# A change to a kernel

A Trainium2 kernel in raw Bass. Each change is traced through the code before it is run; then its result is given, and at the end why.

## The inputs

From the reference program:

~~~python
kernel_name = 'mk_xattn_ffn_d2_seqx_r4_a445f1'
~~~

The reference program's inputs, by name, type and shape:

~~~text
x: float32 [16, 128, 256]
ctx_1024: float32 [16, 128, 256]
mask_BxS2_if1: int32 [16, 128]
L0_xattn_igate_w: float32 [8, 768]
L0_xattn_igate_b: float32 [8]
L0_xattn_fgate_w: float32 [8, 768]
L0_xattn_fgate_b: float32 [8]
L0_xattn_ln_scale: float32 [256]
L0_ffn_w_gate: int32 [768, 256]
L0_ffn_w_up: int32 [768, 256]
L0_ffn_w_down: int32 [256, 768]
L1_xattn_W: float32 [256, 256]
L1_xattn_diagonal: float32 [256]
L1_ffn_w1_w: float32 [1024, 256]
L1_ffn_w1_s: float32 [1024]
L1_ffn_w2_w: float32 [1024, 256]
L1_ffn_w2_s: float32 [1024]
L1_ffn_h1_w: float32 [1024, 1024]
L1_ffn_h1_s: float32 [1024]
L1_ffn_h2_w: float32 [1024, 1024]
L1_ffn_h2_s: float32 [1024]
L1_ffn_w3_w: float32 [256, 1024]
L1_ffn_w3_s: float32 [256]
~~~

## The kernel

This version passes the check below. Parts that the changes do not touch are left out, as marked.

~~~python
from contextlib import ExitStack
import concourse.bass as bass
from concourse import mybir
from concourse.alu_op_type import AluOpType as ALU
ACT = mybir.ActivationFunctionType
F32 = mybir.dt.float32
F32R = mybir.dt.float32r
BF16 = mybir.dt.bfloat16
I32 = mybir.dt.int32
U16 = mybir.dt.uint16
AX = mybir.AxisListType
P = 128
NB, S, D = 16, 128, 256
NH, DH = 8, 32
KD = D // P
Q = 4
G = NB // Q
GT = Q * S
HB = 768
MB = HB // P
HD = 1024
MD = HD // P
VW = DH + 1
PVW = P
UN = 2 * Q
RA = 3 + 3 * Q
MOVES = 16 * 6
MASKED = 1e30
BIG = 3e38
SCALE_B = 1.0 / 127.0
RS_DH = float(DH) ** -0.5
NEG = -10000.0
EXP_ONLY, EXP_AND_LN, SILU = 0, 6, 18
EPS = 1e-6
CONSTS = 16 * 10
W_ALL = 2 * KD * HD + MD * D + 2 * MD * HD
SEC_W1, SEC_W2 = 0, KD * HD
SEC_W3 = 2 * KD * HD
SEC_H1 = SEC_W3 + MD * D
SEC_H2 = SEC_H1 + MD * HD
FLAG_BUFS = 4
FLAG_ITEMS = G * FLAG_BUFS
FLAG_W = W_ALL // FLAG_ITEMS
RING = 2
ITEMS_G = 3 * MD + 2
ROW = 4 * P
class Chain:
    def __init__(self, eng, sem, per, index):
        self.eng, self.sem, self.per, self.base, self.n = eng, sem, per, index * per, 0
    def step(self, ins):
        ins.then_inc(self.sem, 1)
        self.n += 1
    def settle(self):
        self.eng.wait_ge(self.sem, self.base + self.n)
    def settle_apart(self):
        self.settle()
        self.eng.sem_inc(self.sem, 1)
        self.n += 1
    def start_apart(self):
        self.eng.sem_inc(self.sem, 1)
        self.n += 1
    def end(self):
        assert self.n == self.per, (self.n, self.per)
def two_layers(nc, x_in, ctx_in, ctxT_in, mask_in, gw_in, gb_in, lns_in, l0gu_in, l0d_in, xaw_in, diag_in,
# ... lines 65 to 67 left out
    sizes = {F32: 4, F32R: 4, I32: 4, BF16: 2, U16: 2}
    def place(at, name, shape, dt):
        n = sizes[dt]
        for d in shape[1:]:
            n *= d
        t = nc.alloc_sbuf_tensor_at(name, shape, dt, offset=at[0])
        at[0] += (n + 31) // 32 * 32
        return t
    def sem(name):
        return es.enter_context(nc.semaphore(name))
    with es:
# ... lines 79 to 118 left out
        onec = place(base, "onec", [P, 1], F32)
# ... lines 120 to 144 left out
        V = V_row.rearrange("p u q (h w) -> p u q h w", w=VW)
# ... lines 146 to 153 left out
        d1 = [work]
        hA = place(d1, "hA", [P, 2, MD, GT], F32R)
        hBt = place(d1, "hBt", [P, 2, MD, GT], F32R)
        r2 = [max(r1[0], d1[0])]
        r2b = [r2[0] + MD * HD * 4]
        h1 = place([r2[0]], "h1", [P, MD, HD], F32R)
        h2 = place([r2b[0]], "h2", [P, MD, HD], F32R)
        a2 = [r2[0]]
        Qb = place(a2, "Qb", [P, 2, 2, KD, Q, S], F32R)
        kstA = place(a2, "kstA", [P, KD, GT], F32)
        Dt = place(a2, "Dt", [P, 2, Q, S], F32)
        Ct = place(a2, "Ct", [P, 2, Q, S], F32)
        gw = place(a2, "gw", [P, 2, 2 * KD, P], F32R)
        assert a2[0] <= r2b[0]
        a3 = [r2b[0]]
        Rr = place(a3, "Rr", [RA, 2, Q, 2, Q, S], BF16)
        Lr = place(a3, "Lr", [RA, 2, 2, Q, S], BF16)
        gsb = place(a3, "gsb", [2 * NH, GT], F32)
        NR = NH * Q
        gi = place(a3, "gi", [NR, S], F32)
        gf = place(a3, "gf", [NR, S], F32)
        gb = place(a3, "gb", [NR, 2], F32)
        fab = place(a3, "fab", [NR, S], F32)
        fmn = place(a3, "fmn", [NR, S], F32)
        fl = place(a3, "fl", [NR, S], F32)
        one_r = place(a3, "one_r", [NR, S], F32)
        cs = place(a3, "cs", [NR, S], F32)
        Z = place(a3, "Z", [NR, 2, S], F32)
        zr = place(a3, "zr", [NR, 2, S], F32)
        zp = place(a3, "zp", [NR, 3, 2, S], BF16)
        Er = place(a3, "Er", [NR, S], F32)
        b3 = [r2b[0]]
        hB = place(b3, "hB", [P, 2, MB, GT], F32R)
        silB = place(b3, "silB", [P, 2, GT], F32)
        hfB = place(b3, "hfB", [P, 2, GT], F32)
        assert a3[0] <= b3[0]
        ET = place(b3, "ET", [P, 2, NR], F32)
        assert b3[0] <= nc.sbuf_usable_end, b3[0]
        ps = es.enter_context(nc.psum_tensor("ps", [P, 8, GT], F32))
        TR, EX, QK, PV = 0, 2, 4, 6
        GB, UB, OB = 2, 4, 6
        PJ, SCB, ATB = 2, 4, 5
        names = """x_first x_second x_rest ident_ld gw_ld consts mask_ld mask_free hi_ld
            raw_here raw_seen hnm_ready hve_ready lns_ready gw_lo gw_cast const_set mv_ready rstd_ready xn_ready tr_done xhi_done xlo_done x_free
            khi_done klo_done gate_done gate_copied gate_moved ab_ready ln_ready ncs_ready er_ready z_ready
            z_moved er_turned et_ready expo_done d_ready qk_done c_ready pv_done pv_used hstat_ready hrs_ready
            flag_used flag_sums flag_tot flag_ready l0_lo gu_done silu_ready hf_ready hhi_ready hlo_ready
            down_done xA_done xB_done kr_done qr_done krc_done qrc_done sc_done sm_ready al_ready at_done at_ready
            av_done xC_done d_pre d_sil d_h32 d_hi d_lo d_act d_out xD_done
            qb0_set ndiag rrs_ready idb_ready dh_own ot_ready dve_prep dve_a2 dve_unit dve_b centred dve_d pool_own act_own out_done pe_own w_ld h1_ld h2_ld""".split()
        s = {n: sem(n) for n in names}
        qb_ld = [sem(f"qb_ld{i}") for i in range(2)]
        flag_ld = [sem(f"flag_ld{i}") for i in range(FLAG_BUFS)]
        ring_ld = [sem(f"ring_ld{i}") for i in range(RING)]
        ctxT_ld = [sem(f"ctxT_ld{i}") for i in range(2)]
        v_ld = [sem(f"v_ld{i}") for i in range(2)]
        Cts = (Ct, CtB)
        def out_slot(q):
            return ps[:, (OB, OB + 1, UB, UB + 1)[q], 0:D]
        def tr_bank(c):
            return ps[:, TR + c, :]
        def part_made(eng, part):
            if part < 2:
                eng.wait_ge(s["dve_a2"], (6, 8)[part])
            else:
                eng.wait_ge(s["z_ready"], 1)
        def move_rows(sp, u):
            for part in range(3):
                sp.dma_start(Rr[part:part + 1, u, :, :, :, :], zp[:, part, 0, :]).then_inc(s["z_moved"], 16)
                sp.dma_start(Lr[3 + part * Q:3 + part * Q + Q, u, :, :, :], zp[:, part, 1, :])\
                    .then_inc(s["z_moved"], 16)
        block = es.enter_context(nc.Block())
        @block.sync
        def _(sp):
            sp.dma_start(x[:, 0:Q, :], x_in[0:Q].rearrange("b s d -> s b d")).then_inc(s["x_first"], 16)
            sp.dma_start(graw[:, :, :], gw_in).then_inc(s["gw_ld"], 16)
            sp.dma_start(kstA[:, :, :], ctxT_in[:, :, 0:GT]).then_inc(ctxT_ld[0], 16)
            sp.dma_start(idf[:, :], ident_in).then_inc(s["ident_ld"], 16)
            sp.dma_start(gb[:, :], gb_in).then_inc(s["consts"], 16)
            for u in range(2):
                sp.dma_start(Rr[3:RA, u, :, :, :, :], ones_rows_in[3:RA]).then_inc(s["consts"], 16)
                sp.dma_start(Lr[0:3, u, :, :, :], ones_rows_in[0:3, 0]).then_inc(s["consts"], 16)
            sp.dma_start(tri[:, :, :], tri_in).then_inc(s["consts"], 16)
            sp.dma_start(x[:, Q:2 * Q, :], x_in[Q:2 * Q].rearrange("b s d -> s b d")).then_inc(s["x_second"], 16)
            sp.dma_start(lns[:, :], lns_in.partition_broadcast(P)).then_inc(s["consts"], 16)
            sp.dma_start(s3[:, :], s3_in.partition_broadcast(P)).then_inc(s["consts"], 16)
            sp.dma_start(scol[:, :, :], s_cols_in).then_inc(s["consts"], 16)
            sp.dma_start(diag[:, :], diag_in).then_inc(s["consts"], 16)
            sp.wait_ge(s["klo_done"], 1)
            sp.dma_start(kstA[:, :, :], ctxT_in[:, :, GT:2 * GT]).then_inc(ctxT_ld[1], 16)
            def values(g, u):
                for q in range(Q):
                    sp.dma_start(V[:, u, q, 0:NH, 0:DH],
                                 ctx_in[Q * g + q].rearrange("t (h d) -> t h d", d=DH)).then_inc(v_ld[u], 16)
            def queries_in(g, u, q):
                if q == 0:
                    sp.wait_ge(s["xlo_done"], KD * (g + 1))
                    sp.wait_ge(s["xhi_done"], KD * (g + 1))
                sp.wait_ge(s["qk_done"], UN * g + 2 * q + 2)
                for j in range(Q):
                    sp.dma_start(Qb[DH * j:DH * j + DH, q % 2, :, :, j, :].bitcast(F32),
                                 xT[DH * j:DH * j + DH, u, :, :, q * S:(q + 1) * S].bitcast(F32))\
                        .then_inc(qb_ld[q % 2], 16)
            def gates_in(g):
                sp.wait_ge(s["gate_copied"], g + 1)
                sp.dma_start(gi[:, :], gsb[0:NH, :].rearrange("h (q t) -> h q t", q=Q)).then_inc(s["gate_moved"], 16)
                sp.dma_start(gf[:, :], gsb[NH:2 * NH, :].rearrange("h (q t) -> h q t", q=Q))\
                    .then_inc(s["gate_moved"], 16)
            def lead_in(g, u):
                sp.wait_ge(s["z_ready"], g + 1)
                move_rows(sp, u)
                queries_in(g, u, 0)
                queries_in(g, u, 1)
            sp.wait_ge(s["const_set"], 2)
            sp.wait_ge(s["qb0_set"], 1)
            values(0, 0)
            sp.wait_ge(s["gate_copied"], 1)
            sp.dma_start(gi[:, :], gsb[0:NH, :].rearrange("h (q t) -> h q t", q=Q)).then_inc(s["gate_moved"], 16)
            queries_in(0, 0, 0)
            for g in range(2, G):
                sp.dma_start(x[:, Q * g:Q * g + Q, :], x_in[Q * g:Q * g + Q].rearrange("b s d -> s b d"))\
                    .then_inc(s["x_rest"], 16)
            for part in range(3):
                part_made(sp, part)
                sp.dma_start(Rr[part:part + 1, 0, :, :, :, :], zp[:, part, 0, :]).then_inc(s["z_moved"], 16)
            queries_in(0, 0, 1)
            with sp.Fori(0, 2) as i:
                for u in range(2):
                    g = 2 * i + u
                    gn = g + 1 if u == 0 else G // 2
                    with sp.If(i < 1):
                        sp.wait_ge(s["klo_done"], 2 + u)
                        sp.dma_start(kstA[:, :, :], ctxT_in[:, :, (2 + u) * GT:(3 + u) * GT])\
                            .then_inc(ctxT_ld[u], 16)
                    queries_in(g, u, 2)
                    def early():
                        gates_in(gn)
                        sp.wait_ge(s["pv_done"], Q * g + 2)
                        values(gn, 1 - u)
                    if u == 0:
                        early()
                    else:
# ... lines 296 to 331 left out
            def stores(g):
                for q in range(Q):
                    sp.wait_ge(s["xD_done"], Q + Q * g + q + 1)
                    sp.dma_start(out[Q * g + q], x[:, Q * g + q, :]).then_inc(s["out_done"], 16)
            with sp.If(fl_reg > 0):
                sp.wait_ge(s["w_ld"], 48)
                with sp.Fori(0, G) as g:
                    n = 0
                    def block_in(dst, src):
                        nonlocal n
                        if n < RING:
                            sp.wait_ge(s["d_out"], Q * g + 1)
                        else:
                            sp.wait_ge(s["d_pre"], 3 * MD * g + n - RING + 1)
                        sp.dma_start(dst, src).then_inc(ring_ld[n % RING], 16)
                        n += 1
# ... lines 348 to 358 left out
            with sp.Else():
                for g in range(G):
                    stores(g)
            sp.wait_ge(s["out_done"], 16 * NB)
        @block.gpsimd
        def _(pool):
            own = [0]
            def step(ins):
                ins.then_inc(s["pool_own"], 1)
                own[0] += 1
            def settle():
                pool.wait_ge(s["pool_own"], own[0])
            step(nc.gpsimd.memset(mhalf[:, :], -0.5))
            step(nc.gpsimd.memset(gw[:, :, :, :].bitcast(F32), 0.0))
            nc.gpsimd.memset(Qb[:, 0, :, :, :, :].bitcast(F32), 0.0).then_inc(s["qb0_set"], 1)
            nc.gpsimd.memset(V[:, :, :, :, :], 1.0).then_inc(s["const_set"], 1)
            def inv_root(n):
                pool.wait_ge(s["mv_ready"], n + 1)
                nc.gpsimd.tensor_tensor(rstd[:, :], ve[:, :], mhalf[:, :], ALU.pow).then_inc(s["rstd_ready"], 1)
            step(nc.gpsimd.memset(epsD[:, :], 1e-5 * D))
            settle()
            inv_root(0)
            pool.wait_ge(s["gw_ld"], 16)
            step(nc.gpsimd.tensor_tensor(gsum[:, :, :], graw[:, KD:2 * KD, :], graw[:, 2 * KD:3 * KD, :], ALU.add))
            settle()
            W = 2 * NH
            step(nc.gpsimd.tensor_copy(gw[:, 0, 0:KD, 0:W], graw[:, 0:KD, :]))
            step(nc.gpsimd.tensor_copy(gw[:, 0, KD:2 * KD, 0:W], gsum[:, :, :]))
            settle()
            nc.gpsimd.tensor_tensor(gw[:, 1, 0:KD, 0:W], graw[:, 0:KD, :], gw[:, 0, 0:KD, 0:W], ALU.subtract)\
                .then_inc(s["gw_lo"], 1)
            nc.gpsimd.tensor_tensor(gw[:, 1, KD:2 * KD, 0:W], gsum[:, :, :], gw[:, 0, KD:2 * KD, 0:W], ALU.subtract)\
                .then_inc(s["gw_lo"], 1)
            def k_lo(n, kst, u):
                pool.wait_ge(s["khi_done"], n + 1)
                nc.gpsimd.tensor_tensor(kT[:, u, 1, :, :], kst, kT[:, u, 0, :, :], ALU.subtract)\
                    .then_inc(s["klo_done"], 1)
            inv_root(1)
            pool.wait_ge(s["z_moved"], MOVES)
            def pieces(i, u):
                gu = (slice(None), bass.ds(i, 1), u)
                pool.dma_start(l0[:, bass.ds(i, 1), u, :], l0gu_in[gu]).then_inc(s["hi_ld"], 16)
                pool.dma_start(rawgu[:, bass.ds(i, 1), u, :], l0gu_in[gu]).then_inc(s["hi_ld"], 16)
                if u == 0:
                    pool.dma_start(xaw[:, 0, bass.ds(i, 1), :], xaw_in[:, bass.ds(i, 1), :]).then_inc(s["hi_ld"], 16)
                    pool.dma_start(rawx[:, bass.ds(i, 1), :], xaw_in[:, bass.ds(i, 1), :]).then_inc(s["hi_ld"], 16)
                else:
                    m = bass.ds(i * (MB // 2), MB // 2)
                    pool.dma_start(l0d[:, m, :], l0d_in[:, m, :]).then_inc(s["hi_ld"], 16)
                    pool.dma_start(rawd[:, bass.ds(i, 1), :, :].rearrange("p a m w -> p (a m) w"), l0d_in[:, m, :])\
                        .then_inc(s["hi_ld"], 16)
            pieces(0, 0)
            def lows(i):
                nc.gpsimd.tensor_tensor(xaw[:, 1, bass.ds(i, 1), :], rawx[:, bass.ds(i, 1), :],
                                        xaw[:, 0, bass.ds(i, 1), :], ALU.subtract).then_inc(s["l0_lo"], 1)
            def h_root(b, par):
                pool.wait_ge(s["hstat_ready"], b + 1)
                nc.gpsimd.tensor_tensor(hve[:, par:par + 1], hss[:, par:par + 1], epsD[:, 0:1], ALU.add)\
                    .then_inc(s["hve_ready"], 1)
                pool.wait_ge(s["hve_ready"], b + 1)
                nc.gpsimd.tensor_tensor(hrs[:, par:par + 1], hve[:, par:par + 1], mhalf[:, 0:1], ALU.pow)\
                    .then_inc(s["hrs_ready"], 1)
# ... lines 421 to 448 left out
            for k in range(MD):
                pool.dma_start(h1[:, k, :], w_all_in[:, SEC_H1 + k * HD:SEC_H1 + (k + 1) * HD])\
                    .then_inc(s["h1_ld"], 16)
            for g in range(G):
                if 1 <= g < 3:
# ... lines 454 to 459 left out
            pool.dma_start(w1[:, :, :], w_all_in[:, SEC_W1:SEC_W2].rearrange("p (k f) -> p k f", k=KD))\
                .then_inc(s["w_ld"], 16)
            pool.dma_start(w2[:, :, :], w_all_in[:, SEC_W2:SEC_W3].rearrange("p (k f) -> p k f", k=KD))\
                .then_inc(s["w_ld"], 16)
            pool.dma_start(w3[:, :, :], w_all_in[:, SEC_W3:SEC_H1].rearrange("p (k f) -> p k f", k=MD))\
                .then_inc(s["w_ld"], 16)
            with pool.Fori(0, 2) as i:
                for u in range(2):
# ... lines 468 to 470 left out
                    for c in range(MD // G):
                        k = g * (MD // G) + c
                        pool.dma_start(h2[:, bass.ds(k, 1), :], w_all_in[:, bass.ds(k * HD + SEC_H2, HD)])\
                            .then_inc(s["h2_ld"], 16)
                    if u == 0:
                        inv_root(2 * G + g + 2)
# ... lines 477 to 489 left out
        def _(pe):
# ... lines 491 to 495 left out
            def turn_x(n, first=False):
                pe.wait_ge(s["xn_ready"], n + 1)
                if not first:
                    pe.wait_ge(s["xlo_done"], KD * n)
                for c in range(KD):
                    for q in range(Q):
                        last = nc.tensor.transpose(ps[:, TR + c, q * S:(q + 1) * S], xn[:, q, c * P:(c + 1) * P],
                                                   idf[:, :])
                last.then_inc(s["tr_done"], 1)
            def three(o, lhs, rhs, first, last, wait_next=None):
                mm(o, lhs(0), rhs(0), start=first, stop=False)
                mm(o, lhs(0), rhs(1), start=False, stop=False)
                if wait_next:
                    wait_next()
                return mm(o, lhs(1), rhs(0), start=False, stop=last)
            def both(o, lhs, rhs, first, last):
                mm(o, lhs(0), rhs(0), start=first, stop=False)
                return mm(o, lhs(1), rhs(1), start=False, stop=last)
# ... lines 514 to 519 left out
                    if c == 0:
                        pe.wait_ge(s["xlo_done"], KD * (g + 1))
                    if c == KD:
                        pe.wait_ge(s["klo_done"], g + 1)
                    src = (lambda p, c=c: xT[:, u, p, c, :]) if c < KD else (lambda p, c=c: kT[:, u, p, c - KD, :])
                    last = three(bank, lambda p, c=c: gw[:, p, c, :], src, n == 0, n == 2 * KD - 1)
                last.then_inc(s["gate_done"], 1)
            def turn_e(g, bank=TR + 1):
                pe.wait_ge(s["er_ready"], g + 1)
                pe.sem_inc(s["pe_own"], 1)
                nc.tensor.transpose(ps[:, bank, 0:NR], Er[:, :], idf[0:NR, 0:NR]).then_inc(s["er_turned"], 1)
            def expo(g, u, k):
                q, quad = k // 2, k % 2
                n = UN * g + k
                if k == 0:
                    pe.wait_ge(s["z_moved"], MOVES * (g + 1))
                    pe.wait_ge(s["d_ready"], n + 1)
                mm(ps[:, EX + quad, :], Lr[:, u, quad, q, :], Rr[:, u, :, quad, q, :],
                   start=True, stop=False)
                mm(ps[:, EX + quad, :], idb[:, :], tri[:, :, :], start=False, stop=True)\
                    .then_inc(s["expo_done"], 1)
            def qk(g, u, k):
                q, quad = k // 2, k % 2
                n = UN * g + k
                if quad == 0:
                    pe.wait_ge(qb_ld[q % 2], 64 * (2 * g + q // 2 + 1))
                pe.wait_ge(s["c_ready"], n + 1)
                three(ps[:, QK + quad, :], lambda p: kT[:, u, p, quad, q * S:(q + 1) * S],
                      lambda p: Qb[:, q % 2, p, quad, :, :], True, True,
                      (lambda: pe.wait_ge(s["d_ready"], n + 2)) if quad == 0 else None).then_inc(s["qk_done"], 1)
            def pv(b, par, nth, q, next_unit=None):
# ... lines 551 to 562 left out
            def flag_total():
                pe.wait_ge(s["flag_sums"], 1)
                pe.wait_ge(s["xlo_done"], KD * (G + 1))
                mm(ps[0:1, TR, 0:1], fsum[:, 0:1], onec[:, :], start=True, stop=True).then_inc(s["flag_tot"], 1)
            def spin(n, a, b):
                for _ in range(n):
                    mm(ps[:, PV, :], a, b, start=True, stop=True)
            pe.wait_ge(s["qb0_set"], 1)
            spin(16, Qb[:, 0, 0, 0, 0, :], Qb[:, 0, 0, 1, :, :])
            pe.wait_ge(s["ident_ld"], 16)
            turn_x(0, True)
            pe.wait_ge(s["gw_lo"], 2)
            pe.wait_ge(s["idb_ready"], 1)
            gates(0, 0, ctx_first=True)
            spin(11, kT[:, 0, 0, 0, 0:P], kT[:, 0, 0, 1, :])
            turn_x(1)
            pe.wait_ge(s["gate_copied"], 1)
            pe.wait_ge(s["consts"], CONSTS)
            spin(10, kT[:, 0, 0, 0, 0:P], kT[:, 0, 0, 1, :])
            turn_e(0, PV + 1)
# ... lines 583 to 608 left out
                    def ahead():
                        pe.wait_ge(s["gate_copied"], gn + 1)
                        pe.wait_ge(s["et_ready"], gn + 1)
                        turn_x(g + 2 if u == 0 else 3)
# ... lines 613 to 616 left out
            def last_pv():
                pv(NB - 1, 1, 2, Q - 1)
                pe.wait_ge(s["d_ready"], UN * G + 2)
# ... lines 620 to 622 left out
            def rounds(loop, two):
                if loop:
                    with pe.Fori(0, 2) as i:
                        two(i)
                else:
                    for i in range(2):
                        two(i)
            def only_first(loop, i, f):
                if loop:
                    if_more(pe, i, f)
                elif i == 0:
                    f()
            def stage_b(general):
                def up_w(a, c, m):
                    at = slice(m * P, (m + 1) * P)
                    return rawgu[:, a, c, at] if general else l0[:, a, c, at]
                def down_w(k):
                    return rawd[:, k // (MB // 2), k % (MB // 2), :] if general else l0d[:, k, :]
                def seen(view):
                    return view.bitcast(F32) if general else view
                def two(i):
# ... lines 644 to 662 left out
                        def down(q, ks):
                            for k in ks:
                                if q == 0:
                                    pe.wait_ge(s["hlo_ready"], MB * g + k + 3)
                                last = both(out_slot(q),
                                            lambda p: seen(hB[:, p, k, q * S:(q + 1) * S]),
                                            lambda p: down_w(k), k == 0, k == MB - 1)
                            if k == MB - 1:
                                last.then_inc(s["down_done"], 1)
# ... lines 672 to 681 left out
            def keys(g, u):
                pe.wait_ge(s["klo_done"], G + g + 1)
                for m in range(KD):
                    pe.wait_ge(s["qrc_done"], KD * g + m + 1)
                    for c in range(KD):
                        last = three(ps[:, PJ + m, :], lambda p: xaw[:, p, c, m * P:(m + 1) * P],
                                     lambda p: kT[:, u, p, c, :], c == 0, c == KD - 1)
                    last.then_inc(s["kr_done"], 1)
            def queries(g, u):
                pe.wait_ge(s["xlo_done"], KD * (2 * G + g + 1))
                for m in range(KD):
                    pe.wait_ge(s["krc_done"], KD * g + m + 1)
                    for c in range(KD):
                        last = three(ps[:, PJ + m, :], lambda p: xaw[:, p, c, m * P:(m + 1) * P],
                                     lambda p: xT[:, u, p, c, :], c == 0, c == KD - 1)
                    last.then_inc(s["qr_done"], 1)
            def stage_c(loop):
# ... lines 699 to 702 left out
                def flag_total():
                    pe.wait_ge(s["flag_sums"], 2)
                    pe.wait_ge(s["at_ready"], 2)
                    mm(ps[0:1, ATB, 0:1], fsum[:, 1:2], onec[:, :], start=True, stop=True).then_inc(s["flag_tot"], 1)
                def two(i):
                    for u in range(2):
# ... lines 709 to 723 left out
            def scores(g):
                turn_x(2 * G + g + 1)
                pe.wait_ge(s["qrc_done"], KD * g + 2 * KD)
                pe.wait_ge(s["sm_ready"], Q * g + Q)
                for q in range(Q):
                    for c in range(KD):
                        last = mm(ps[:, SCB, q * S:(q + 1) * S], qr[:, c, q * S:(q + 1) * S],
                                  kr[:, c, q * S:(q + 1) * S], start=(c == 0), stop=(c == KD - 1))
                last.then_inc(s["sc_done"], 1)
            def turn_al(g):
                pe.wait_ge(s["at_ready"], g + 1)
                for q in range(Q):
                    pe.wait_ge(s["al_ready"], Q * g + q + 1)
                    last = nc.tensor.transpose(ps[:, ATB, q * S:(q + 1) * S], al[:, q, :], idf[:, :])
                last.then_inc(s["at_done"], 1)
            def weighted(g, u, nth):
                pe.wait_ge(s["at_ready"], g + 2)
                pe.wait_ge(v_ld[u], 16 * Q * nth)
                pe.wait_ge(s["xC_done"], Q * g + 2)
                for q in range(Q):
                    mm(ps[:, OB + q // 2, (q % 2) * D:(q % 2 + 1) * D].rearrange("p (h d) -> p h d", d=DH),
                       alT[:, q, :], V[:, u, q, 0:NH, 0:DH], start=True, stop=True).then_inc(s["av_done"], 1)
            def first_tile(w, bank, m, ks=range(KD)):
                for k in ks:
                    pe.wait_ge(s["xlo_done"], KD * 3 * G + k + 1)
                    last = wide(ps[:, bank + m, :], lambda k, p: w[:, k, m * P:(m + 1) * P],
                                lambda k, p: xT[:, 0, p, k, :], k, KD, False)
                return last
            def last_group_filled():
                pe.wait_ge(s["w_ld"], 48)
                for k in range(KD):
                    for m in range(2):
                        first_tile(w1, 2, m, (k,))
                pe.wait_ge(s["sm_ready"], Q * (G + 1))
                first_tile(w2, 4, 0).then_inc(s["d_pre"], 1)
                turn_al(G - 1)
                weighted(G - 1, 1, 4)
                first_tile(w2, 4, 1).then_inc(s["d_pre"], 1)
            def weights_here():
                pe.wait_ge(s["w_ld"], 48)
                pe.wait_ge(s["h1_ld"], 16 * MD)
                pe.wait_ge(s["h2_ld"], 16 * MD)
            def wide(o, lhs, rhs, k, n_k, general):
                for p in range(2):
                    a, b = lhs(k, p), rhs(k, p)
                    if general:
                        a, b = a.bitcast(F32), b.bitcast(F32)
                    last = mm(o, a, b, start=(k == 0 and p == 0), stop=(k == n_k - 1 and p == 1))
                return last
            def stage_d(general, filled=False):
                weights_here()
                rounds(general, lambda i: two_groups(general, i, filled))
# ... lines 776 to 781 left out
                        def block_wait():
                            if general:
                                pe.wait_ge(ring_ld[item % RING], 16 * ((ITEMS_G // RING) * g + item // RING + 1))
                        def block_free(last, name):
                            nonlocal item
                            last.then_inc(s[name], 1)
                            item += 1
# ... lines 789 to 837 left out
                        def out_part(q, ks):
                            for k in ks:
                                if q == 0:
                                    pe.wait_ge(s["d_lo"], d0 + 2 + 2 * MD + k + 1)
                                if general:
                                    rhs = lambda k, p: ring[:, (item + k // Q) % RING, 2 * (k % Q):2 * (k % Q) + 2, :]
                                else:
                                    rhs = lambda k, p: w3[:, k, :]
                                last = wide(out_slot(q), lambda k, p: src[:, p, k, q * S:(q + 1) * S],
                                            rhs, k, MD, general)
                            if k == MD - 1:
                                last.then_inc(s["d_out"], 1)
# ... lines 850 to 875 left out
        def _(act):
# ... lines 877 to 881 left out
            def x_hi(n, par):
                for c in range(KD):
                    act.wait_ge(s["tr_done"], n + 1)
                    fn(xT[:, par, 0, c, :], tr_bank(c), ACT.Copy).then_inc(s["xhi_done"], 1)
            def k_hi(nth, kst, par):
                act.wait_ge(ctxT_ld[par], 16 * nth)
                fn(kT[:, par, 0, :, :], kst, ACT.Copy).then_inc(s["khi_done"], 1)
            def head_stats(b, par):
                act.wait_ge(s["pv_used"], b + 2)
                flat = hm[:, par, :, :].rearrange("p h d -> p (h d)")
                fn(spill[:, :], flat, ACT.Copy, scale=-1.0 / D, accum_out=hnm[:, par:par + 1])\
                    .then_inc(s["hnm_ready"], 1)
                act.wait_ge(s["hnm_ready"], b + 1)
                fn(spill[:, :], flat, ACT.Square, bias=hnm[:, par:par + 1], accum_out=hss[:, par:par + 1])\
                    .then_inc(s["hstat_ready"], 1)
            def gate_copy(g, bank=TR):
                act.wait_ge(s["gate_done"], g + 1)
                fn(gsb[:, :], ps[0:2 * NH, bank, :], ACT.Copy).then_inc(s["gate_copied"], 1)
            def log_part(g):
                act.wait_ge(s["ab_ready"], g + 1)
                fn(fl[:, :], fab[:, :], ACT.Exp, scale=-1.0).then_inc(s["act_own"], 1)
                act.wait_ge(s["act_own"], g + 1)
                fn(fl[:, :], fl[:, :], ACT.Ln, bias=1.0).then_inc(s["ln_ready"], 1)
            def floor_part(g):
                act.wait_ge(s["ncs_ready"], g + 1)
                fn(Er[:, :], Er[:, :], ACT.Exp).then_inc(s["er_ready"], 1)
            def low_sum(view, to, name, over=None):
                low = view.bitcast(U16).rearrange("p (w a) -> p w a", a=2)[:, :, 0:1]
                fn((view if over is None else over).rearrange("p (w a) -> p w a", a=1), low, ACT.Copy, accum_out=to).then_inc(s[name], 1)
            def table_set(n):
                nc.scalar.add_instruction(mybir.InstLoadActFuncSet(name=nc.get_next_instruction_name(),
                                                                   engine=mybir.EngineType.Activation,
                                                                   act_func_set_id=n))
            def flag_sum():
                act.wait_ge(s["raw_seen"], G + G // 2)
                fn(facc[:, 0:2 * G], facc[:, 0:2 * G], ACT.Copy, accum_out=fsum[:, 0:1]).then_inc(s["flag_sums"], 1)
            table_set(EXP_AND_LN)
            k_hi(1, kstA[:, :, :], 0)
            x_hi(0, 0)
            gate_copy(0, QK)
            act.wait_ge(s["gate_copied"], 1)
            act.dma_start(gf[:, :], gsb[NH:2 * NH, :].rearrange("h (q t) -> h q t", q=Q)).then_inc(s["gate_moved"], 16)
            log_part(0)
            k_hi(1, kstA[:, :, :], 1)
            x_hi(1, 1)
            floor_part(0)
            for part in range(3):
                part_made(act, part)
                act.dma_start(Lr[3 + part * Q:3 + part * Q + Q, 0, :, :, :], zp[:, part, 1, :])\
                    .then_inc(s["z_moved"], 16)
            with act.Fori(0, 2) as i:
                for u in range(2):
                    g = 2 * i + u
                    gn = g + 1 if u == 0 else G // 2
                    more = (lambda f: f()) if u == 0 else (lambda f: if_more(act, i, f))
                    for k in range(UN):
# ... lines 938 to 940 left out
                        act.wait_ge(s["c_ready"], n + 1)
                        fn(Dt[:, quad, :, :], ps[:, EX + quad, :].rearrange("p (j t) -> p j t", j=Q), ACT.Exp,
                           scale=-1.0).then_inc(s["d_ready"], 1)
                        if k == 0:
                            if u == 0:
# ... lines 946 to 982 left out
            def look():
                n, m = seen[0], seen[0] % FLAG_BUFS
                act.wait_ge(flag_ld[m], 16 * (n // FLAG_BUFS + 1))
                low_sum(looked[m][:, :], facc[:, 2 * G + n:2 * G + n + 1], "flag_used")
                seen[0] += 1
            for g in range(G):
                for m in range(MB + 1):
# ... lines 990 to 995 left out
                    if m:
                        act.wait_ge(s["hf_ready"], n + 2)
                        fn(hB[:, 0, m - 1, :], hfB[:, (m - 1) % 2, :], ACT.Copy).then_inc(s["hhi_ready"], 1)
                    if g and m in (1, 3):
                        look()
# ... lines 1001 to 1009 left out
            act.wait_ge(s["flag_used"], FLAG_ITEMS + FLAG_BUFS)
            fn(facc[:, 2 * G:], facc[:, 2 * G:], ACT.Copy, accum_out=fsum[:, 1:2]).then_inc(s["flag_sums"], 1)
            def relu_keys(g):
                for m in range(KD):
                    act.wait_ge(s["kr_done"], KD * g + m + 1)
                    fn(kr[:, m, :], ps[:, PJ + m, :], ACT.Relu).then_inc(s["krc_done"], 1)
            table_set(EXP_ONLY)
            act.wait_ge(s["down_done"], NB)
# ... lines 1018 to 1031 left out
            with act.Fori(0, 2) as i:
                for u in range(2):
# ... lines 1034 to 1037 left out
                    for m in range(MD + 1):
# ... lines 1039 to 1043 left out
                        if m:
                            act.wait_ge(s["d_h32"], MD * g + m + 2)
                            if m == 1 and u == 0:
                                act.wait_ge(s["av_done"], NB + 2 * Q)
                            fn(dst[:, 0, m - 1, :], h32[:, (m - 1) % 2, :], ACT.Copy).then_inc(s["d_hi"], 1)
                    for idx in range(MD, 3 * MD):
                        m, L = idx % MD, idx // MD
# ... lines 1051 to 1061 left out
        def _(dve):
# ... lines 1063 to 1076 left out
            def x_stats(n, b0):
                ch = Chain(dve, s["dve_prep"], 2 * Q + 1, n)
                for q in range(Q):
                    ch.step(v.bn_stats(st6[:, q, :], x[:, b0 + q, :]))
                ch.settle_apart()
                for q in range(Q):
                    ch.step(v.bn_aggr(mv[:, q, :], st6[:, q, :]))
                ch.settle()
                ch.end()
                v.tensor_scalar(ve[:, :], mv[:, :, 1], 1e-5, None, ALU.add).then_inc(s["mv_ready"], 1)
            def x_norm(n, b0):
                dve.wait_ge(s["rstd_ready"], n + 1)
                for q in range(Q):
                    last = v.tensor_scalar(xn[:, q, :], x[:, b0 + q, :], mv[:, q, 0:1], rstd[:, q:q + 1],
                                           ALU.subtract, ALU.mult)
                last.then_inc(s["xn_ready"], 1)
            def x_lo(n, par):
                for c in range(KD):
                    dve.wait_ge(s["xhi_done"], KD * n + c + 1)
                    v.tensor_tensor(xT[:, par, 1, c, :], tr_bank(c), xT[:, par, 0, c, :], ALU.subtract)\
                        .then_inc(s["xlo_done"], 1)
            def k_lo(n, par):
                dve.wait_ge(s["khi_done"], n + 1)
                v.tensor_tensor(kT[:, par, 1, :, :], kstA[:, :, :], kT[:, par, 0, :, :], ALU.subtract)\
                    .then_inc(s["klo_done"], 1)
            A2 = 8
            def gate_a(g):
                dve.wait_ge(s["gate_moved"], 32 * (g + 1))
                ch = Chain(dve, s["dve_a2"], A2, g)
                ch.step(v.tensor_scalar(fmn[:, :], gf[:, :], gb[:, 1:2], None, ALU.add))
                ch.settle()
                v.scalar_tensor_tensor(out=fab[:, :], in0=fmn[:, :], scalar=-1.0, in1=fmn[:, :], op0=ALU.mult,
                                       op1=ALU.max).then_inc(s["ab_ready"], 1)
                return ch
# ... lines 1111 to 1124 left out
            def gate_c(g, ch):
                ch.step(v.tensor_copy(zp[:, 0, :, :], Z[:, :, :]))
                ch.settle()
                ch.step(v.tensor_tensor(zr[:, :, :], Z[:, :, :], zp[:, 0, :, :], ALU.subtract))
                ch.settle()
                ch.step(v.tensor_copy(zp[:, 1, :, :], zr[:, :, :]))
                ch.settle()
                v.tensor_tensor(zp[:, 2, :, :], zr[:, :, :], zp[:, 1, :, :], ALU.subtract).then_inc(s["z_ready"], 1)
                ch.end()
            def floor_copy(g, par, bank=TR + 1):
                dve.wait_ge(s["er_turned"], g + 1)
                v.tensor_scalar(ET[:, par, :], ps[:, bank, 0:NR], EPS, None, ALU.add).then_inc(s["et_ready"], 1)
            def weigh(g, k):
                n, q, quad = UN * g + k, k // 2, k % 2
                dve.wait_ge(s["d_ready"], n + 3)
                dve.wait_ge(s["qk_done"], n + 5)
                dve.wait_ge(s["pv_done"], Q * g + q + 1)
                v.scalar_tensor_tensor(out=Cts[q % 2][:, quad, :, :].rearrange("p j t -> p (j t)"),
                                       in0=ps[:, QK + quad, :], scalar=RS_DH,
                                       in1=Dt[:, quad, :, :].rearrange("p j t -> p (j t)"),
                                       op0=ALU.mult, op1=ALU.mult).then_inc(s["c_ready"], 1)
            def centre(b, par):
                h = hm[:, par, :, :].rearrange("p h d -> p (h d)")
                dve.wait_ge(s["lns_ready"], 1)
                dve.wait_ge(s["hrs_ready"], b + 1)
                v.scalar_tensor_tensor(out=h, in0=h, scalar=hnm[:, par:par + 1], in1=lns[:, :],
                                       op0=ALU.add, op1=ALU.mult).then_inc(s["centred"], 1)
            def add_on(b, par):
                dve.wait_ge(s["centred"], b + 1)
                v.scalar_tensor_tensor(out=x[:, b, :], in0=hm[:, par, :, :].rearrange("p h d -> p (h d)"),
                                       scalar=hrs[:, par:par + 1], in1=x[:, b, :],
                                       op0=ALU.mult, op1=ALU.add).then_inc(s["xA_done"], 1)
            def head_norm(b, q):
                centre(b, q % 2)
                add_on(b, q % 2)
            def finish(b, par, q, norm=False):
                if norm:
                    centre(b - 1, (q - 1) % 2)
                ch = Chain(dve, s["dve_unit"], 4, b)
                pvb = ps[:, PV:PV + 2, 0:Q * PVW].rearrange("p a (j w) -> p a j w", j=Q)
                floor = ET[:, par, :].rearrange("p (j a q) -> p a j q", a=2, q=Q)[:, :, :, q]
# ... lines 1166 to 1169 left out
                if norm:
                    add_on(b - 1, (q - 1) % 2)
                ch.settle()
                ch.step(v.tensor_tensor(den[:, 1, :, :], den[:, 0, :, :], den[:, 1, :, :], ALU.max))
                ch.settle()
                ch.step(v.reciprocal(den[:, 2, :, :], den[:, 1, :, :]))
                ch.settle()
                v.tensor_tensor(hm[:, q % 2, :, :].rearrange("p (a j) d -> p a j d", a=2), pvb[:, :, :, 0:DH],
                                den[:, 2, :, :].rearrange("p a (j o) -> p a j o", o=1).to_broadcast([P, 2, Q, DH]),
                                ALU.mult).then_inc(s["pv_used"], 1)
                ch.end()
            def flag_one():
                dve.wait_ge(s["flag_tot"], 1)
                v.tensor_scalar(fint[:, 0:1], ps[0:1, TR, 0:1], 0.0, None, ALU.is_gt).then_inc(s["flag_ready"], 1)
            v.memset(one_r[:, :], 1.0)
            v.memset(onec[:, :], 1.0)
            v.memset(facc[:, :], 0.0)
            v.memset(Qb[:, 1, :, :, :, :].bitcast(F32), 0.0).then_inc(s["const_set"], 1)
            dve.wait_ge(s["x_first"], 16)
            x_stats(0, 0)
            x_norm(0, 0)
            dve.wait_ge(s["ident_ld"], 16)
            v.tensor_copy(idb[:, :], idf[:, :]).then_inc(s["idb_ready"], 1)
            k_lo(0, 0)
            x_lo(0, 0)
            dve.wait_ge(s["x_second"], 16)
            x_stats(1, Q)
            x_norm(1, Q)
            dve.wait_ge(s["consts"], CONSTS)
            v.tensor_scalar(diag[:, :], diag[:, :], -1.0, None, ALU.mult).then_inc(s["ndiag"], 1)
            ch = gate_a(0)
            gate_b(0, ch)
# ... lines 1202 to 1221 left out
                            def close():
                                finish(last, 1 - u, Q - 1, norm=True)
# ... lines 1224 to 1286 left out
            dve.wait_ge(s["xB_done"], NB + Q)
            dve.wait_ge(s["ndiag"], 1)
            def mask(g):
                dve.wait_ge(s["mask_ld"], 16 * (g + 1))
                v.tensor_scalar(mf[:, :, :], mk[:, :, :], NEG, -NEG, ALU.mult, ALU.add).then_inc(s["mask_free"], 1)
            def add_values(g):
                dve.wait_ge(s["rrs_ready"], g + 1)
                for q in range(Q):
                    b = Q * g + q
                    if q % 2 == 0:
                        dve.wait_ge(s["av_done"], b + 2 * Q + 2)
                    v.scalar_tensor_tensor(out=x[:, b, :], in0=ps[:, OB + q // 2, (q % 2) * D:(q % 2 + 1) * D],
                                           scalar=rrs[:, q:q + 1],
                                           in1=x[:, b, :], op0=ALU.mult, op1=ALU.add).then_inc(s["xC_done"], 1)
            def flag_two():
                dve.wait_ge(s["flag_tot"], 2)
                v.tensor_scalar(fint[:, 1:2], ps[0:1, ATB, 0:1], 0.0, None, ALU.is_gt).then_inc(s["flag_ready"], 1)
            def scale_queries(g):
                for m in range(KD):
                    dve.wait_ge(s["qr_done"], KD * g + m + 1)
                    v.tensor_scalar(qr[:, m, :], ps[:, PJ + m, :], 0.0, diag[:, m:m + 1], ALU.max, ALU.mult)\
                        .then_inc(s["qrc_done"], 1)
            scale_queries(0)
            mask(0)
            with dve.Fori(0, 2) as i:
                for u in range(2):
# ... lines 1313 to 1320 left out
                    dve.sem_inc(s["dve_d"], 1)
# ... lines 1322 to 1337 left out
                    more(lambda: mask(gn))
                    v.reciprocal(rrs[:, :], rsm[:, :]).then_inc(s["rrs_ready"], 1)
                    more(lambda: add_values(g))
            for i in range(2):
                for u in range(2):
# ... lines 1343 to 1359 left out
                    for idx in range(MD, 3 * MD):
# ... lines 1361 to 1374 left out
                        dve.wait_ge(s["d_act"], d0 + idx + 3)
                        v.tensor_copy(dst[:, 0, m, :], h32[:, m % 2, :]).then_inc(s["dh_own"], 1)
                        dve.wait_ge(s["dh_own"], 2 * MD * g + idx - MD + 1)
                        v.tensor_tensor(dst[:, 1, m, :], h32[:, m % 2, :], dst[:, 0, m, :], ALU.subtract)\
                            .then_inc(s["d_lo"], 1)
                    for q in range(Q):
# ... lines 1381 to 1383 left out
                        v.tensor_tensor(ot[:, q % 2, :], out_slot(q), s3[:, :], ALU.mult)\
                            .then_inc(s["ot_ready"], 1)
                        dve.wait_ge(s["ot_ready"], b + 1)
                        v.tensor_tensor(x[:, b, :], x[:, b, :], ot[:, q % 2, :], ALU.add).then_inc(s["xD_done"], 1)
def if_later(eng, i, f):
    with eng.If(i > 0):
        f()
def if_more(eng, i, f):
    with eng.If(i < 1):
        f()
def kernel(x, ctx_1024, mask_BxS2_if1, L0_xattn_igate_w, L0_xattn_igate_b, L0_xattn_fgate_w, L0_xattn_fgate_b,
# ... lines 1395 to 1400 left out
    def rows(w):
        t = np.asarray(w).T
        return np.ascontiguousarray(t.reshape(t.shape[0] // P, P, t.shape[1]).transpose(1, 0, 2))
    def cols(v):
        return np.asarray(v).reshape(-1, P).T
# ... lines 1406 to 1444 left out
    args = {k: nc.dram_tensor(k, a.shape, mybir.dt.from_np(a.dtype), kind="ExternalInput").ap()
            for k, a in arrays.items()}
    args["out"] = nc.dram_tensor("out", (NB, S, D), F32, kind="ExternalOutput").ap()
# ... lines 1448 to 1451 left out
~~~

## The check

Each version is built for the chip and then run in the instruction-level simulator with its race detector on. The run must end, and the outputs must be finite and agree with the reference within bounds. A version can fail by a data race, a semaphore race, a deadlock, NaN or inf, wrong values, a read of memory that it has not written, or a refusal by the build. The simulator fills memory that was never written with NaN and refuses most reads of bytes that still belong to an earlier tile.

## Change 1, to the kernel above

~~~diff
--- before.py
+++ after.py
@@ -32,7 +32,7 @@
 NEG = -10000.0
 EXP_ONLY, EXP_AND_LN, SILU = 0, 6, 18
 EPS = 1e-6
-CONSTS = 16 * 10
+CONSTS = 16 * 6
 W_ALL = 2 * KD * HD + MD * D + 2 * MD * HD
 SEC_W1, SEC_W2 = 0, KD * HD
 SEC_W3 = 2 * KD * HD
@@ -166,8 +166,8 @@
         gw = place(a2, "gw", [P, 2, 2 * KD, P], F32R)
         assert a2[0] <= r2b[0]
         a3 = [r2b[0]]
-        Rr = place(a3, "Rr", [RA, 2, Q, 2, Q, S], BF16)
-        Lr = place(a3, "Lr", [RA, 2, 2, Q, S], BF16)
+        Rr = place(a3, "Rr", [P, 2, Q, 2, Q, S], BF16)
+        Lr = place(a3, "Lr", [P, 2, 2, Q, S], BF16)
         gsb = place(a3, "gsb", [2 * NH, GT], F32)
         NR = NH * Q
         gi = place(a3, "gi", [NR, S], F32)
@@ -200,7 +200,7 @@
             flag_used flag_sums flag_tot flag_ready l0_lo gu_done silu_ready hf_ready hhi_ready hlo_ready
             down_done xA_done xB_done kr_done qr_done krc_done qrc_done sc_done sm_ready al_ready at_done at_ready
             av_done xC_done d_pre d_sil d_h32 d_hi d_lo d_act d_out xD_done
-            qb0_set ndiag rrs_ready idb_ready dh_own ot_ready dve_prep dve_a2 dve_unit dve_b centred dve_d pool_own act_own out_done pe_own w_ld h1_ld h2_ld""".split()
+            qb0_set ndiag rrs_ready idb_ready rows_zero0 rows_zero1 rows_ld0 rows_ld1 onec_set dh_own ot_ready dve_prep dve_a2 dve_unit dve_b centred dve_d pool_own act_own out_done pe_own w_ld h1_ld h2_ld""".split()
         s = {n: sem(n) for n in names}
         qb_ld = [sem(f"qb_ld{i}") for i in range(2)]
         flag_ld = [sem(f"flag_ld{i}") for i in range(FLAG_BUFS)]
@@ -230,11 +230,13 @@
             sp.dma_start(kstA[:, :, :], ctxT_in[:, :, 0:GT]).then_inc(ctxT_ld[0], 16)
             sp.dma_start(idf[:, :], ident_in).then_inc(s["ident_ld"], 16)
             sp.dma_start(gb[:, :], gb_in).then_inc(s["consts"], 16)
-            for u in range(2):
-                sp.dma_start(Rr[3:RA, u, :, :, :, :], ones_rows_in[3:RA]).then_inc(s["consts"], 16)
-                sp.dma_start(Lr[0:3, u, :, :, :], ones_rows_in[0:3, 0]).then_inc(s["consts"], 16)
+            def constant_rows(u):
+                sp.wait_ge(s[f"rows_zero{u}"], 2)
+                sp.dma_start(Rr[3:RA, u, :, :, :, :], ones_rows_in[3:RA]).then_inc(s[f"rows_ld{u}"], 16)
+                sp.dma_start(Lr[0:3, u, :, :, :], ones_rows_in[0:3, 0]).then_inc(s[f"rows_ld{u}"], 16)
             sp.dma_start(tri[:, :, :], tri_in).then_inc(s["consts"], 16)
             sp.dma_start(x[:, Q:2 * Q, :], x_in[Q:2 * Q].rearrange("b s d -> s b d")).then_inc(s["x_second"], 16)
+            constant_rows(0)
             sp.dma_start(lns[:, :], lns_in.partition_broadcast(P)).then_inc(s["consts"], 16)
             sp.dma_start(s3[:, :], s3_in.partition_broadcast(P)).then_inc(s["consts"], 16)
             sp.dma_start(scol[:, :, :], s_cols_in).then_inc(s["consts"], 16)
@@ -277,6 +279,7 @@
                 part_made(sp, part)
                 sp.dma_start(Rr[part:part + 1, 0, :, :, :, :], zp[:, part, 0, :]).then_inc(s["z_moved"], 16)
             queries_in(0, 0, 1)
+            constant_rows(1)
             with sp.Fori(0, 2) as i:
                 for u in range(2):
                     g = 2 * i + u
@@ -389,6 +392,8 @@
                 .then_inc(s["gw_lo"], 1)
             nc.gpsimd.tensor_tensor(gw[:, 1, KD:2 * KD, 0:W], gsum[:, :, :], gw[:, 0, KD:2 * KD, 0:W], ALU.subtract)\
                 .then_inc(s["gw_lo"], 1)
+            nc.gpsimd.memset(Rr[:, 1, :, :, :, :].bitcast(F32), 0.0).then_inc(s["rows_zero1"], 1)
+            nc.gpsimd.memset(Lr[:, 1, :, :, :].bitcast(F32), 0.0).then_inc(s["rows_zero1"], 1)
             def k_lo(n, kst, u):
                 pool.wait_ge(s["khi_done"], n + 1)
                 nc.gpsimd.tensor_tensor(kT[:, u, 1, :, :], kst, kT[:, u, 0, :, :], ALU.subtract)\
@@ -532,6 +537,7 @@
                 q, quad = k // 2, k % 2
                 n = UN * g + k
                 if k == 0:
+                    pe.wait_ge(s[f"rows_ld{u}"], 32)
                     pe.wait_ge(s["z_moved"], MOVES * (g + 1))
                     pe.wait_ge(s["d_ready"], n + 1)
                 mm(ps[:, EX + quad, :], Lr[:, u, quad, q, :], Rr[:, u, :, quad, q, :],
@@ -916,6 +922,12 @@
                 act.wait_ge(s["raw_seen"], G + G // 2)
                 fn(facc[:, 0:2 * G], facc[:, 0:2 * G], ACT.Copy, accum_out=fsum[:, 0:1]).then_inc(s["flag_sums"], 1)
             table_set(EXP_AND_LN)
+            act.wait_ge(s["onec_set"], 1)
+            for view in (Rr[:, 0, :, :, :, :].rearrange("p j a q t -> p (j a q t)"),
+                         Lr[:, 0, :, :, :].rearrange("p a q t -> p (a q t)")):
+                words = view.bitcast(F32)
+                fn(words, onec[:, :].to_broadcast([P, words.shape[1]]), ACT.Copy, scale=0.0)\
+                    .then_inc(s["rows_zero0"], 1)
             k_hi(1, kstA[:, :, :], 0)
             x_hi(0, 0)
             gate_copy(0, QK)
@@ -1182,7 +1194,7 @@
                 dve.wait_ge(s["flag_tot"], 1)
                 v.tensor_scalar(fint[:, 0:1], ps[0:1, TR, 0:1], 0.0, None, ALU.is_gt).then_inc(s["flag_ready"], 1)
             v.memset(one_r[:, :], 1.0)
-            v.memset(onec[:, :], 1.0)
+            v.memset(onec[:, :], 1.0).then_inc(s["onec_set"], 1)
             v.memset(facc[:, :], 0.0)
             v.memset(Qb[:, 1, :, :, :, :].bitcast(F32), 0.0).then_inc(s["const_set"], 1)
             dve.wait_ge(s["x_first"], 16)
~~~

### Trace

1. Hunks in order.
- `CONSTS` goes from 160 to 96.
- `Rr` and `Lr` grow from 15 partitions (`RA = 3 + 12`) to 128.
- New semaphores: `rows_zero0`, `rows_zero1`, `rows_ld0`, `rows_ld1`, `onec_set`.
- SP: the four row loads leave `consts` and become `constant_rows(u)`, with a wait on `rows_zero{u}`. Call 0 comes after the `x_second` load, call 1 before the first `Fori`.
- Pool: two memsets of the u=1 halves, after `gw_lo`.
- PE: `expo` waits `rows_ld{u}` at 32 when k is 0.
- ACT: two Copy writes zero the u=0 halves, after a wait on `onec_set`.
- DVE: the `onec` memset increments `onec_set`.

2. Does 96 match the remaining increments? Loads still on `consts`: `gb`, `tri`, `lns`, `s3`, `scol`, `diag`. Six times 16 is 96. The old total was these plus 2 × 2 row loads, which gives ten. The DVE and PE waits at `CONSTS` therefore need every one of the six in full, and no partial count can satisfy them.

3. Does the widening move any tensor? `place` multiplies `shape[1:]` only. `Rr` stays 2·4·2·4·128·2 = 16384 bytes per partition, `Lr` 4096. Every later offset in `a3` is the same, and so are the space asserts.

4. Which bytes are newly owned? They are partitions 15 to 127 of the first 20480 bytes from `r2b[0]`. Among the printed names, `h2` and `hB` also start there. `hB` has `[P, 2, MB, GT]` in F32R, 24576 bytes on 128 partitions, so its writes already crossed partitions 0 to 14 of these bytes. Whatever holds `hB` and `h2` back until the last `expo` matmul covers the same instruction, which now merely reads more partitions. The new zero writes occur once, at the start, well before stage B; the chain is followed in step 9. Lines 79 to 153 are partly left out, but `r2` is the maximum of `r1` and `d1`, which puts the printed lists below `r2b[0]`.

5. ACT operand legality. `Rr[:, 0, ...]` flattens to 4·2·4·128 = 4096 BF16, or 2048 words. `Lr[:, 0, ...]` is 1024 BF16, or 512 words. Both are contiguous and start on multiples of 4 bytes. The input is `onec[:, :].to_broadcast([P, 2048])`, a step of zero on a `[P, 1]` tensor, read in SBUF. With `ACT.Copy, scale=0.0` the result is 1.0 × 0.0 = 0; the Trainium skill's ScalarE page gives `func(scale * in + bias)`. `head_stats` already uses Copy with a scale. The body of `fn` is left out. Is `onec` NaN at the time? `act.wait_ge(s["onec_set"], 1)` waits for the memset itself, so it holds 1.0.

6. Pool operand legality. `Rr[:, 1, :, :, :, :].bitcast(F32)` is `[P, 4, 2, 4, 64]` contiguous, starting 8192 bytes into the tensor. It has the same rank as the existing memset of `Qb[:, 0, :, :, :, :].bitcast(F32)`. The `Lr` view has one dimension fewer. Both targets are SBUF, and word-wide zeros are the right BF16 zeros.

7. Zero against constant rows. For u=0 the two Copies each add 1, and SP waits `rows_zero0 >= 2`, so both have completed before the loads to `Rr[3:15, 0]` and `Lr[0:3, 0]` are issued. For u=1 the same holds with the two memsets and `rows_zero1`. The counters are separate, so the wait has only one pair of increments that can meet it.

8. Zero against the split rows of u=0. SP writes `Rr[part:part+1, 0]` later in its own stream, after the `rows_zero0` wait. ACT itself issues `Lr[3 + part * Q:...]`, and ACT issuing a DMA does not by itself prove that its own Copy to `Lr` has landed. What orders it? `part_made(act, 0)` waits `dve_a2 >= 6`. The DVE steps come after `gate_a`, which waits `gate_moved >= 32`. That total of 32 needs both the ACT load of `gf` and the SP load of `gi`, and SP issues `gi` after its `rows_zero0` wait. That gives Copy, `rows_zero0`, SP, `gi`, `gate_moved`, DVE, `dve_a2`, ACT. The edge exists through semaphores.

9. Zero against the split rows of u=1. `move_rows(sp, 1)` belongs to `lead_in` calls, whose placement in lines 296 to 331 is left out. The printed stream before the first `Fori` makes no move to u=1, and `constant_rows(1)` precedes that loop, so SP has seen `rows_zero1 >= 2` before such moves. Partitions 0 to 2 and 3 to 14 of each tensor are divided between constants and split rows with no overlap. Later writers of the region follow PE reads that wait on `rows_ld1`, so they follow the memset too.

10. PE. `expo(0, 0, 0)` waits `rows_ld0 >= 32`, `z_moved >= 96` and `d_ready`. The value 32 is the sum of two loads in full, so both have landed; the skill's DMA page warns about partial counts on a shared semaphore, but nothing else adds here. The matmul reads partitions 0 to 127 of `Lr` and `Rr`. Rows 15 to 127 are ordered through `rows_zero0`, SP and `rows_ld0`. In a middle trip, g=1 u=1, the wait is `rows_ld1 >= 32`, and `z_moved >= 192` covers the split rows. At g=3 it is again 32, already met and never cleared. For k from 1 to 7, PE's program order follows the k=0 wait.

11. Matmul shape and value. Stationary `[128, 128]`, moving `[128, 4·128]` gives 512 columns, one bank. Rows 15 to 127 add 0 × 0. The following `idb` × `tri` matmul already contracts over 128 rows. The sum is the same as with K=15.

12. Can the new waits close a cycle? SP blocks in `constant_rows(0)` on ACT, ACT blocks on `onec_set`, and DVE issues that memset with no earlier printed wait. SP already issued `x_first`, `gw_ld`, `ctxT_ld[0]` and `ident_ld` beforehand. `constant_rows(1)` needs Pool past `inv_root(0)` and `gw_ld`, which depend on `x_first` and `graw` only. The memsets sit before `inv_root(1)`, so they wait for no second batch. `queries_in(0, 0, 1)` wants `qk_done >= 4`; `weigh` waits for n + 5 on the same counter, which implies a lead of 4 added in left-out lines, and this part is unaltered.

13. Other users of the moved waits. `tri` and the other constants stay under `consts`, and `gb` is read by `gate_a` after the DVE wait at 96. The only printed reader of `Rr` and `Lr` is `expo`, and it received the new wait. Five more names leave the printed list, with its arrays, under the 256 semaphores on the core, of which some are reserved.

14. Weighing. No fault was found in the printed lines. The riskiest new access is ACT's zeroing of `Lr[:, 0]` beside its own later split-row DMA; it is closed by `sp.wait_ge(s[f"rows_zero{u}"], 2)` standing before the `gi` load that `gate_a` waits for. Some residual doubt lies in the left-out placements and `fn`. The forecast is that the version builds, ends and agrees with the reference.

Verdict before the run: it passes the check (chance of passing: 88 in 100).

### Result

The version passed the check. It also gave the right result on a Trainium2 chip.

## Why change 1 passed

A near version failed with a semaphore race:

~~~text
SemaphoreRace: SP (I-188) increments semaphore 183:rows_ld from 32 to 48 and is not ordered after PE (I-11836)'s wait for it >= 32, which can be met by SP (I-151) (incremented it to 16), SP (I-152) (incremented it to 32) and also by SP (I-152) (incremented it to 32) and this update: on hardware the wait may pass after either.
~~~

From that version to this one:

~~~diff
--- before.py
+++ after.py
@@ -201,5 +201,5 @@
             down_done xA_done xB_done kr_done qr_done krc_done qrc_done sc_done sm_ready al_ready at_done at_ready
             av_done xC_done d_pre d_sil d_h32 d_hi d_lo d_act d_out xD_done
-            qb0_set ndiag rrs_ready idb_ready rows_zero0 rows_zero1 rows_ld onec_set dh_own ot_ready dve_prep dve_a2 dve_unit dve_b centred dve_d pool_own act_own out_done pe_own w_ld h1_ld h2_ld""".split()
+            qb0_set ndiag rrs_ready idb_ready rows_zero0 rows_zero1 rows_ld0 rows_ld1 onec_set dh_own ot_ready dve_prep dve_a2 dve_unit dve_b centred dve_d pool_own act_own out_done pe_own w_ld h1_ld h2_ld""".split()
         s = {n: sem(n) for n in names}
         qb_ld = [sem(f"qb_ld{i}") for i in range(2)]
@@ -233,6 +233,6 @@
             def constant_rows(u):
                 sp.wait_ge(s[f"rows_zero{u}"], 2)
-                sp.dma_start(Rr[3:RA, u, :, :, :, :], ones_rows_in[3:RA]).then_inc(s["rows_ld"], 16)
-                sp.dma_start(Lr[0:3, u, :, :, :], ones_rows_in[0:3, 0]).then_inc(s["rows_ld"], 16)
+                sp.dma_start(Rr[3:RA, u, :, :, :, :], ones_rows_in[3:RA]).then_inc(s[f"rows_ld{u}"], 16)
+                sp.dma_start(Lr[0:3, u, :, :, :], ones_rows_in[0:3, 0]).then_inc(s[f"rows_ld{u}"], 16)
             sp.dma_start(tri[:, :, :], tri_in).then_inc(s["consts"], 16)
             sp.dma_start(x[:, Q:2 * Q, :], x_in[Q:2 * Q].rearrange("b s d -> s b d")).then_inc(s["x_second"], 16)
@@ -538,5 +538,5 @@
                 n = UN * g + k
                 if k == 0:
-                    pe.wait_ge(s["rows_ld"], 32 * (u + 1))
+                    pe.wait_ge(s[f"rows_ld{u}"], 32)
                     pe.wait_ge(s["z_moved"], MOVES * (g + 1))
                     pe.wait_ge(s["d_ready"], n + 1)
~~~

The place most easily broken is the completion of the constant rows. Full-height matmuls in `expo` need both loads of their half, and SP never waits for the first pair before it reaches `constant_rows(1)`. The line that keeps this right is `pe.wait_ge(s[f"rows_ld{u}"], 32)`: each half has its own counter, and exactly two loads of 16 ever add to it, so 32 can only mean both have landed.

The near version put all four loads on one `rows_ld` and waited `32 * (u + 1)`. Its message says that I-188's step from 32 to 48 is not ordered after PE's wait for 32, so that update could help to meet the wait. I-151 and I-152 are likely the first pair and I-188 the first load of the second. The SP wait before it, `qk_done` at 4, did not order it; likely lead increments in left-out lines meet that value.

The deciding rule is in the message, and the Trainium skill's DMA page agrees: two DMAs in flight on one semaphore can fill each other's count.

The zeroing is ordered too. Both writes of a half precede SP's loads through `rows_zero{u}`. ACT's later `Lr` rows follow through the `gi` load, `gate_moved` at 32 and `dve_a2`. The chip result was right.

The trace in hindsight. The forecast was right. Step 10 decided it, with step 7 for the zeroing: 32 is two full loads and nothing else adds to that counter. It did not say that one shared counter would fail, which the near run shows. Step 12 inferred the lead of 4 on `qk_done` from `weigh`. Step 9 rested on left-out lines for the `lead_in` calls and the later writers, and step 5 left the body of `fn` open. The pass settles these doubts for the simulator, and the right result on the chip agrees with it.

To carry over. When DMA loads for two buffer halves are split off onto new semaphores, check for each wait short of the total that only the loads it needs can be in flight on that counter; if the second pair is ordered neither after the first wait nor after the completion of the first pair, either each half gets its own counter or the wait takes the total of both pairs.
